# Re-ordering of the first two hidden-layer trips across GpSimd, ScalarE and VectorE (weight rounding, hidden halves and their hi/lo splits)

A Trainium2 kernel in raw Bass, reviewed for correctness before it was run.

## The reference

~~~python
import numpy as np
import jax
import jax.numpy as jnp
def _softmax(x, axis=-1):
    return jax.nn.softmax(x, axis=axis)
def _gelu(x):
    return jax.nn.gelu(x, approximate=True)
def _silu(x):
    return jax.nn.silu(x)
def _sigmoid(x):
    return jax.nn.sigmoid(x)
def _layernorm(x, axis=-1, eps=1e-05):
    m = jnp.mean(x, axis=axis, keepdims=True)
    v = jnp.var(x, axis=axis, keepdims=True)
    return (x - m) / jnp.sqrt(v + eps)
def _scatter_add(tgt, idx, src, axis=0):
    return tgt.at[idx].add(src)
def _segment_sum(src, seg, n):
    return jax.ops.segment_sum(src, seg, n)
kernel_name = 'mk_cond_resid_d2_seqx_r4_969e3c'
def setup_inputs(seed: int=0):
    np.random.seed(seed)
    _w = jnp.asarray
    def _rec_inputs():
        import jax
        import jax.numpy as jnp
        _rk = jax.random.key(seed)
        x = -0.0005207 + 1.001 * jax.random.normal(jax.random.fold_in(_rk, 1), (2, 1024, 256), jnp.float32)
        _lenS = 1024 - jax.random.randint(jax.random.fold_in(_rk, 7), (2,), 0, max(1, 1024 // 4) + 1, jnp.int32)
        _lenS2 = 1024 - jax.random.randint(jax.random.fold_in(_rk, 8), (2,), 0, max(1, 1024 // 4) + 1, jnp.int32)
        fside_Bx8_0 = jax.random.uniform(jax.random.fold_in(_rk, 11), (2, 8), jnp.float32, 0.0, 0.556406)
        condB_sharedgateprob = jax.random.uniform(jax.random.fold_in(_rk, 12), (2,), jnp.float32, 0.0, 0.794948)
        itok_B_0_2 = jax.random.randint(jax.random.fold_in(_rk, 13), (2,), 0, 3, jnp.int32)
        return (x, fside_Bx8_0, condB_sharedgateprob, itok_B_0_2)
    x, fside_Bx8_0, condB_sharedgateprob, itok_B_0_2 = _rec_inputs()
    def _L0_cond_setup():
        import jax, jax.numpy as jnp
        import numpy as np
        E, B, S, D, F = (8, 2, 256, 256, 1024)
        key = jax.random.key(seed)
        ks = jax.random.split(key, 9)
        sc_d = 1.0 / np.sqrt(D)
        sc_f = 1.0 / np.sqrt(F)
        hidden_states = jax.random.normal(ks[0], (B, S, D), dtype=jnp.float32)
        gating_probs = jax.nn.softmax(jax.random.normal(ks[1], (B, E), dtype=jnp.float32), axis=-1)
        shared_gate_prob = jax.nn.sigmoid(jax.random.normal(ks[2], (B, 1), dtype=jnp.float32))
        Wg = jax.random.normal(ks[3], (E, D, F), dtype=jnp.float32) * sc_d
        Wu = jax.random.normal(ks[4], (E, D, F), dtype=jnp.float32) * sc_d
        Wd = jax.random.normal(ks[5], (E, F, D), dtype=jnp.float32) * sc_f
        Sg = jax.random.normal(ks[6], (D, F), dtype=jnp.float32) * sc_d
        Su = jax.random.normal(ks[7], (D, F), dtype=jnp.float32) * sc_d
        Sd = jax.random.normal(ks[8], (F, D), dtype=jnp.float32) * sc_f
        return {'hidden_states': hidden_states, 'gating_probs': gating_probs, 'shared_gate_prob': shared_gate_prob, 'Wg': Wg, 'Wu': Wu, 'Wd': Wd, 'Sg': Sg, 'Su': Su, 'Sd': Sd}
    _L0_cond_all = _L0_cond_setup()
    _L0_cond_in = {k: v for k, v in _L0_cond_all.items() if k in ('Wg', 'Wu', 'Wd', 'Sg', 'Su', 'Sd')}
    del _L0_cond_all
    def _L1_cond_setup():
        import jax, jax.numpy as jnp
        import numpy as np
        NEG_INF = -1e+30
        key = jax.random.key(seed)
        k1, k2, k3, k4, k5 = jax.random.split(key, 5)
        B, S, D, A = (16, 256, 256, 64)
        hidden = jax.random.normal(k1, (B, S, D), dtype=jnp.float32)
        W1 = jax.random.normal(k2, (D, A), dtype=jnp.float32) / np.sqrt(D)
        b1 = jax.random.normal(k3, (A,), dtype=jnp.float32) * 0.01
        v = jax.random.normal(k4, (A,), dtype=jnp.float32) / np.sqrt(A)
        prompt_type_ids = jax.random.randint(k5, (B,), 0, 3, dtype=jnp.int32)
        return {'hidden': hidden, 'W1': W1, 'b1': b1, 'v': v, 'prompt_type_ids': prompt_type_ids}
    _L1_cond_all = _L1_cond_setup()
    _L1_cond_in = {k: v for k, v in _L1_cond_all.items() if k in ('W1', 'b1', 'v')}
    del _L1_cond_all
    return {'x': x, 'fside_Bx8_0': fside_Bx8_0, 'condB_sharedgateprob': condB_sharedgateprob, 'itok_B_0_2': itok_B_0_2, 'L0_cond_Wg': _L0_cond_in['Wg'], 'L0_cond_Wu': _L0_cond_in['Wu'], 'L0_cond_Wd': _L0_cond_in['Wd'], 'L0_cond_Sg': _L0_cond_in['Sg'], 'L0_cond_Su': _L0_cond_in['Su'], 'L0_cond_Sd': _L0_cond_in['Sd'], 'L1_cond_W1': _L1_cond_in['W1'], 'L1_cond_b1': _L1_cond_in['b1'], 'L1_cond_v': _L1_cond_in['v']}
def reference(x, fside_Bx8_0, condB_sharedgateprob, itok_B_0_2, L0_cond_Wg, L0_cond_Wu, L0_cond_Wd, L0_cond_Sg, L0_cond_Su, L0_cond_Sd, L1_cond_W1, L1_cond_b1, L1_cond_v):
    import jax
    import jax.numpy as jnp
    def _L0_cond_ref(hidden_states, gating_probs, shared_gate_prob, Wg, Wu, Wd, Sg, Su, Sd):
        import jax, jax.numpy as jnp
        import numpy as np
        E, B, S, D, F = (8, 2, 256, 256, 1024)
        h = hidden_states
        g = jnp.einsum('bsd,edf->ebsf', h, Wg)
        u = jnp.einsum('bsd,edf->ebsf', h, Wu)
        expert_outs = jnp.einsum('ebsf,efd->ebsd', jax.nn.silu(g) * u, Wd)
        expert_output = jnp.einsum('be,ebsd->bsd', gating_probs, expert_outs)
        shared = jnp.einsum('bsf,fd->bsd', jax.nn.silu(h @ Sg) * (h @ Su), Sd)
        sg = shared_gate_prob[:, :, None]
        return (1.0 - sg) * expert_output + sg * shared
    def _L1_cond_ref(hidden, W1, b1, v, prompt_type_ids):
        import jax, jax.numpy as jnp
        import numpy as np
        NEG_INF = -1e+30
        B, S, D = hidden.shape
        attn_in = jnp.tanh(jnp.einsum('bsd,da->bsa', hidden, W1) + b1)
        scores = jnp.einsum('bsa,a->bs', attn_in, v)
        idx = jnp.arange(S)
        j = idx[:, None]
        l = idx[None, :]
        prefix_m = l <= j
        postfix_m = l >= j
        cloze_m = l != j
        pt = prompt_type_ids[:, None, None]
        mask = jnp.where(pt == 0, prefix_m[None], jnp.where(pt == 1, postfix_m[None], cloze_m[None]))
        masked_scores = jnp.where(mask, scores[:, None, :], NEG_INF)
        p = jax.nn.softmax(masked_scores, axis=-1)
        cnt = jnp.sum(mask, axis=-1).astype(hidden.dtype)
        pooled = jnp.einsum('bjl,bld->bjd', p, hidden) / cnt[..., None]
        return pooled
    x = x + _L0_cond_ref(x, fside_Bx8_0, condB_sharedgateprob[:, None], L0_cond_Wg, L0_cond_Wu, L0_cond_Wd, L0_cond_Sg, L0_cond_Su, L0_cond_Sd)
    x = x + _L1_cond_ref(x, L1_cond_W1, L1_cond_b1, L1_cond_v, itok_B_0_2)
    return x
_drawn_inputs = setup_inputs
def setup_inputs(seed=0):
    import zlib
    import numpy as np
    out = dict(_drawn_inputs(seed))
    spreads = {}
    factors = {'L1_cond_W1': 19.605, 'L1_cond_b1': 64.0, 'L1_cond_v': 38.561}
    for name, (base, spread) in spreads.items():
        noise = np.random.default_rng([zlib.crc32(name.encode()), seed]).standard_normal(out[name].shape)
        drawn = base * np.exp(spread * noise) if base else spread * noise
        out[name] = jnp.asarray(drawn.astype(out[name].dtype))
    for name, factor in factors.items():
        out[name] = (out[name] * factor).astype(out[name].dtype)
    return out
~~~

## The kernel before

This version passed the check below.

Parts that the change does not touch are left out, as marked.

~~~python
from contextlib import ExitStack
from math import prod
import concourse.bass as bass
from concourse import mybir
F32 = mybir.dt.float32
F32R = mybir.dt.float32r
I32 = mybir.dt.int32
ALU = mybir.AluOpType
ACT = mybir.ActivationFunctionType
AX_X = mybir.AxisListType.X
P = 128
BANK = 512
NEG_INF = -1e30
XQ = {1: 0, 2: 1, 7: 2, 6: 3, 4: 4, 5: 5, 3: 6}
WQ = {1: 0, 2: 1, 3: 2, 5: 3, 7: 4, 6: 5, 4: 6}
NP = 7
def cond_resid_kernel(nc, x, fside, shared_gate, prompt_type, Wg, Wu, Wd, Sg, Su, Sd, W1, b1, v, out):
    B, S, D = x.shape
    E, _, F = Wg.shape
    A = W1.shape[1]
    KD = D // P
    NT = S // BANK
    NJ = S // P
    NEXP = E + 1
    FT = F // P
    PAIR = 2
    LAG = 2
    HB = LAG + 1
    WR = 3
    DR = 3
    DN = 8
    RAWS = 2
    RAWD = 3
    JB = BANK // D
    NB = NJ // JB
    PIECE = 2
    CUT = 32
    XA = D + 2
    LANES = (0, 32, 64, 96)
    LANE = 32
    uses = [(e, f) for e in range(NEXP) for f in range(FT)]
    NU = len(uses)
    groups = [(b, n, n == 0, n == NU - 1) for b in range(B) for n in range(NU)]
    NG = len(groups)
# ... lines 45 to 47 left out
    SPS = NU // PAIR - 1
    KEEP = 3
# ... lines 50 to 52 left out
    with ExitStack() as ctx:
# ... lines 54 to 61 left out
        def bank(name):
            return ctx.enter_context(nc.psum_tensor(name, [P, BANK], F32))
        def banks(name, n):
            return ctx.enter_context(nc.psum_tensor(name, [P, n, BANK], F32))
        def sem(name):
            return ctx.enter_context(nc.semaphore(name))
# ... lines 68 to 105 left out
        LIES = {"a11": [(5, 6)], "s3": [(7, 8)], "s2": [(14, 17)],
# ... lines 107 to 190 left out
        wq_kept = nc.dram_tensor("wq_kept", [NU, P, 2, NP, P], F32, kind="Internal").ap()
        wd_kept = nc.dram_tensor("wd_kept", [NU // PAIR, P, 2, DN, P], F32, kind="Internal").ap()
# ... lines 193 to 244 left out
        silu1_done = sem("silu1_done")
        h_done = [sem(f"h_done{t}") for t in range(NT)]
        h_hi_done = [sem(f"h_hi_done{t}") for t in range(NT)]
        h_split = [sem(f"h_split{t}") for t in range(NT)]
# ... lines 249 to 290 left out
        HEAD = 2
        BLOCKS = ("blkmax", "diag", "before", "after")
        JOINS = ("bias", "max1", "max2")
        CARRIED = ("carg", "earg", "cmax")
        MAXIMA = ("neg", "negr", "negl", "neg0", "neg1")
        dve_steps(0, *BLOCKS, *CARRIED, *JOINS, *MAXIMA[:4], "parg0", "neg1", "parg1", "ediag")
        dve_steps(1, *BLOCKS, *JOINS, *CARRIED, *MAXIMA[:3], "ediag")
        FINISHED = tuple(tuple(f"{n}{j}" for n in ("den", "rden")) for j in range(0, NJ, HEAD))
# ... lines 299 to 304 left out
        ADD_AT = end_of_b[0] + LAG + 1
# ... lines 306 to 309 left out
        COL = e_ps[:, 0:NJ]
        ROW = [ps[:, 0:P] for ps in (g_ps, acc[0][NT - 1])]
        BLK = [ps[:, 0:NJ] for ps in (e_ps, acc[1][NT - 1])]
        MAXB = [[e_ps, e_ps], [acc[d][NT - 1] for d in range(KD)]]
        SUM = [ps[:, 0:XA] for ps in (v_ps[0], g_ps)]
        POOLED_PAIR = [acc_of[0], v_both]
        POOLED = [acc[0][0], acc[1][0], *v_ps]
# ... lines 317 to 321 left out
        ABOUT = {"a11": 0, "a12": 2, "s4": 3, "s1": 4, "s3": 5, "s2": 6, "a22": 7}
        P_BANK = {"a11": acc[0][0][:], "s3": acc[1][0][:], "s2": acc[0][1][:]}
        TURN = acc[1][1][:]
        LAST = [[g_ps[:], v_ps[0]], [acc[0][1], e_ps[:]]]
        ATT = [e_ps, acc[0][0]]
        TURNS = ("a22", "a12", "s1", "s4")
# ... lines 328 to 332 left out
        FIRST_TURN, LAST_TURN = NU + 2, NG - 1
# ... lines 334 to 338 left out
        CONST_STEPS = 1 + 2 * NT + 2 + 4 + 2 + 1 + 3 + 1 + 1 + 1 + 1 + 6 + 3 + 3 + B * (2 + 4 + 6 + 3)
        SQ = {5: 0, 7: 1, 6: 2, 3: 3}
        X1_AT = 20
        BLOCK = {1: (0, 0), 2: (0, 1), 4: (1, 1)}
        ROUNDED = ((1, 2, 4, 7, 6, 5, 3), (1, 2, 7, 6, 4, 5, 3))
        COPIED = (1, 4, 2)
# ... lines 345 to 348 left out
        def x_source(b, q):
            if q in SQ:
                return sum_of(b, q)
            t, k = BLOCK[q]
            return xT[:, b, k, t * BANK:(t + 1) * BANK] if b else acc[k][t][:]
        def h_of(t, i):
            return h1[:] if t else v_ps[i % 2][:]
        block = ctx.enter_context(nc.Block())
        def load_w(queue, m, w, tiles, rows, sem):
# ... lines 358 to 362 left out
        def load_gu(queue, m):
            g, u = (Wg, Wu) if uses[m * PAIR][0] < E else ([Sg], [Su])
            load_w(queue, m, g, range(PAIR), slice(1, 3), staged_g[m % RAWS])
            load_w(queue, m, u, range(PAIR), slice(0, 4, 3), staged_u[m % RAWS])
        def load_d(queue, m):
            e, f = uses[m * PAIR]
            d = Wd[e] if e < E else Sd
            queue.dma_start(raw_d[m % RAWD][:, 0:PAIR * KD, :].rearrange("p (j k) d -> p j (k d)", k=KD),
                            d[f * P:(f + PAIR) * P, :].rearrange("(j p) d -> p j d", p=P)).then_inc(staged_d[m % RAWD], 16)
# ... lines 372 to 378 left out
        def _(sp):
# ... lines 380 to 401 left out
            for n in range(NU):
                m = n // PAIR + RAWS
                sp.wait_ge(gu_split, n + 1)
                if n % PAIR == PAIR - 1 and m < NU // PAIR:
                    load_gu(sp, m)
                sp.dma_start(wq_kept[n], wq[:, n % WR].bitcast(F32)).then_inc(wq_stored[n % WR], 16)
                if n == 1:
                    load_d(sp, 2)
                if 4 <= n < 4 + P // CUT:
                    for k in range(KD):
                        load_x_cut(sp, k, n - 4)
                if n % PAIR == 0 and n // PAIR >= KEEP:
                    keep_d(n // PAIR - KEEP)
            def fetch_d(p):
                k = SP0 + p
                if p < DR:
                    sp.wait_ge(wd_stored[k % DR], (SP0 - 1 - k % DR) // DR * 16 + 16)
                    sp.wait_ge(down_done[1], (k - DR + 1) * PAIR)
                else:
                    q = "s4" if (p - DR) % 2 else "a12"
                    sp.wait_ge(c_used[q], p - DR + 1)
                sp.dma_start(wd[:, k % DR].bitcast(F32), wd_kept[p]).then_inc(wd_fetched[k % DR], 16)
            for n in range(NU):
                i = NU + n
                k = i // PAIR - KEEP
                if n % PAIR == 0 and k < NU // PAIR:
                    keep_d(k)
                sp.wait_ge(wq_stored[i % WR], (NU - 1 - i % WR) // WR * 16 + 16)
                sp.wait_ge(p_done[3], i - WR + 1)
                sp.dma_start(wq[:, i % WR].bitcast(F32), wq_kept[n]).then_inc(wq_fetched[i % WR], 16)
                if n % PAIR == 0 and n:
                    fetch_d(n // PAIR - 1)
            fetch_d(SPS)
# ... lines 435 to 440 left out
        def _(pool):
# ... lines 442 to 461 left out
            def combine(s, cols):
# ... lines 463 to 467 left out
                t_made(nc.gpsimd.tensor_tensor(w[:, 7, :], w[:, 2, :], w[:, 6, :], ALU.subtract))
            def split_d(n):
                if n == 0:
                    pool.wait_ge(staged_d[0], 16)
# ... lines 472 to 551 left out
            def mask_of(b):
                one = slice(b, b + 1)
                const(nc.gpsimd.tensor_scalar(cnt[:, b, :], pos[:], cnt_slope[:, one], cnt_rest[:, one],
                                              ALU.mult, ALU.add))
                const(nc.gpsimd.tensor_scalar(mask[:, b, :], ident[:], w_self[:, one], None, ALU.mult))
                for m, w in ((before, w_before), (after, w_after)):
                    const(nc.gpsimd.tensor_scalar(mask_part[:], m[:], w[:, one], None, ALU.mult))
                    const(nc.gpsimd.tensor_tensor(mask[:, b, :], mask[:, b, :], mask_part[:], ALU.add))
            def block_masks(b):
                one = slice(b, b + 1)
                for m, one_way, other_way in ((blk_mask, blk_before, blk_after), (blk_mask_to, blk_after, blk_before)):
                    const(nc.gpsimd.tensor_scalar(m[:, b, :], one_way[:], w_before[:, one], None, ALU.mult))
                    const(nc.gpsimd.tensor_scalar(blk_part[:], other_way[:], w_after[:, one], None, ALU.mult))
                    const(nc.gpsimd.tensor_tensor(m[:, b, :], m[:, b, :], blk_part[:], ALU.add))
            def mask_ends(b):
                for m in (mask[:, b, :], blk_mask[:, b, :], blk_mask_to[:, b, :]):
                    const(nc.gpsimd.tensor_scalar(m, m, 1.0, -NEG_INF, ALU.subtract, ALU.mult))
            def make_gates():
                pool.wait_ge(gates_loaded, 2 * 16)
                nc.gpsimd.tensor_scalar(sg_rest[:], sg[:], -1.0, 1.0, ALU.mult, ALU.add).then_inc(gate_step, 1)
                nc.gpsimd.tensor_copy(gates[:, :, E:NEXP], sg[:].unsqueeze(2)).then_inc(gate_step, 1)
                pool.wait_ge(gate_step, 2)
                nc.gpsimd.tensor_tensor(gates[:, :, 0:E], probs[:], sg_rest[:].unsqueeze(2).broadcast_to([P, B, E]),
                                        ALU.mult).then_inc(gate_step, 1)
            combine_pair(0)
            for n in range(NU):
                if n % PAIR == 0 and n + PAIR < NU:
                    combine_pair(n // PAIR + 1)
                if n == 0:
                    make_gates()
                if n < PAIR:
                    split_d(n)
                if n == 0:
                    hi, lo = weights(PAIR)
                    pool.wait_ge(gu_hi_done, PAIR + 1)
                    pool.wait_ge(gu_split, PAIR)
                    nc.gpsimd.tensor_tensor(lo[:], raw[:, 1, 1:8, 0:P], hi[:].bitcast(F32), ALU.subtract).then_inc(gu_split, 1)
                k = n // PAIR - 1
                if n % PAIR == 0:
                    if k >= 1:
                        rest_d(k)
                    if k >= 1:
                        rest_td(k - 1)
                elif k >= 0:
                    sums_d(k)
            last = NU // PAIR - 1
            rest_d(last)
            rest_td(last - 1)
            sums_d(last)
            rest_td(last)
            def rest_carry(b, n):
                half, rows = slice(n * BANK, (n + 1) * BANK), slice(LANES[2], LANES[2] + LANE)
                pool.wait_ge(carry_rounded, b * NT + n + 1)
                nc.gpsimd.tensor_tensor(carry_r[b][rows, half], carry[b][rows, half],
                                        carry_r[b][rows, half].bitcast(F32), ALU.subtract).then_inc(carry_done, 1)
            def sums_h(p):
                i = NU + p * PAIR
                pool.wait_ge(h_done[1], i + 1)
                pool.wait_ge(h_done[0], i + 1)
                if p:
                    pool.wait_ge(c_split["s2"], p)
                    pool.wait_ge(sum_made["s4"], p)
                nc.gpsimd.tensor_tensor(s3[:], a_own[:], a21[p % 2][:], ALU.subtract).then_inc(sum_made["s3"], 1)
                pool.wait_ge(sum_made["s3"], p + 1)
                pool.wait_ge(h_done[1], i + 2)
                nc.gpsimd.tensor_tensor(a21[p % 2][:], a21[p % 2][:], a_own[:], ALU.add).then_inc(sum_made["s1"], 1)
                pool.wait_ge(c_split["s3"], p + 1)
                nc.gpsimd.tensor_tensor(s3[:], a_own[:], s3[:], ALU.subtract).then_inc(sum_made["s2"], 1)
                pool.wait_ge(sum_made["s2"], p + 1)
                pool.wait_ge(h_done[0], i + 2)
                pool.wait_ge(c_split["a12"], p + 1)
                nc.gpsimd.tensor_tensor(a12[:], a12[:], s3[:], ALU.subtract).then_inc(sum_made["s4"], 1)
# ... lines 624 to 677 left out
        def _(act):
# ... lines 679 to 688 left out
            def round_x(b, q):
                if q in SQ:
                    act.wait_ge(s_done[b], SQ[q] + 1)
                elif b == 0:
                    act.wait_ge(xT_done, BLOCK[q][0] * KD + BLOCK[q][1] + 1)
                else:
                    act.wait_ge(x_turned, BLOCK[q][1] * NT + BLOCK[q][0] + 1)
                nc.scalar.activation(xs_hi[b][:, XQ[q], :], x_source(b, q), ACT.Copy).then_inc(xs_hi_done[b], 1)
            def round_w(n):
                act.wait_ge(t_step, 3 * (n // PAIR + 2 if n >= PAIR else n + 1))
                if n >= WR:
                    act.wait_ge(p_done[3], n - WR + 1)
                    act.wait_ge(wq_stored[n % WR], n // WR * 16)
                s, j = n // PAIR % RAWS, n % PAIR
                part = slice(2 if n == 1 else 0, NP)
                nc.scalar.activation(weights(n)[0][:, part, :], raw[:, s, 1 + part.start:8, j * P:(j + 1) * P],
                                     ACT.Copy).then_inc(gu_hi_done, 1)
# ... lines 706 to 716 left out
            def seed(i):
                act.wait_ge(p_done[1], i + 1)
                if i >= NU + 2:
                    act.wait_ge(h_done[0], i - 1)
                elif i >= 2:
                    act.wait_ge(h_split[0], i - 1)
# ... lines 723 to 725 left out
            def gate_first(i):
                act.wait_ge(p_done[2], i + 1)
                if i >= 2:
                    act.wait_ge(h_done[0], i - 1)
                nc.scalar.activation(silu0[:, i % 2, :], g_ps[:], ACT.Silu).then_inc(silu0_done, 1)
            def keep_p7(i):
                act.wait_ge(p_done[7], i + 1)
                if i:
                    act.wait_ge(up1_done, i)
                nc.scalar.activation(p7_sb[:], e_ps[:], ACT.Copy).then_inc(p7_copied, 1)
            def keep_v(i):
                act.wait_ge(p_done[6], i + 1)
                if i:
                    act.wait_ge(gate1_done, i)
                nc.scalar.activation(v_part[:], v_ps[i % 2][:], ACT.Copy).then_inc(v_copied, 1)
            def gate_second(i):
                act.wait_ge(gate1_done, i + 1)
                if i:
                    act.wait_ge(h_done[1], i)
                nc.scalar.activation(silu1[:], gate1[:], ACT.Silu).then_inc(silu1_done, 1)
            def round_h(t, i):
                act.wait_ge(h_done[t], i + 1)
                if i >= HB:
                    act.wait_ge(down_done[t], i - HB + 1)
                nc.scalar.activation(h_hi[t][:, i % HB, :], h_of(t, i), ACT.Copy).then_inc(h_hi_done[t], 1)
            def round_c(q, p):
# ... lines 752 to 759 left out
                elif q in ("a12", "s1", "s4"):
                    act.wait_ge(down_done[1], NU if (q, p) in (("s1", 0), ("s4", 0)) else NU - 2)
                i = NU + p * PAIR
                if q == "a11":
                    act.wait_ge(h_done[0], i + 1)
                    src = a_own
                elif q == "a12":
                    act.wait_ge(h_done[0], i + 2)
                    src = a12
                elif q == "a22":
                    act.wait_ge(h_done[1], i + 2)
                    src = a_own
                elif p == SPS:
                    act.wait_ge(h_done[1], i + 1)
                    src = a21[p % 2]
                else:
                    act.wait_ge(sum_made[q], p + 1)
                    src = {"s1": a21[p % 2], "s2": s3, "s3": s3, "s4": a12}[q]
# ... lines 778 to 807 left out
            def exp_carry(b, blocks):
                act.wait_ge(dve_l1, DVE_L1["bias", b])
                for j in blocks:
                    n, at = j * P // BANK, slice(j * P % BANK, j * P % BANK + P)
                    src = carry[b][:, j * P:(j + 1) * P]
                    if b == 0:
                        act.wait_ge(max_copied, n + 1)
                    else:
                        act.wait_ge(max_done, b * NT + n + 1)
                        src = MAXB[b][n][:, at]
# ... lines 818 to 839 left out
                elif k in (6, 7):
                    copy_max(k - 6)
            def second_bank(k):
                if k == 1:
                    copy_row(0)
                elif k in (2, 3):
                    copy_x1(0, k - 1)
            round_x(0, 1)
            round_x(0, 2)
            act.wait_ge(xs_split[0], 1)
            copy_xT(0, BLOCK[1])
            copy_xT(0, BLOCK[4])
            act.wait_ge(xs_split[0], 2)
            copy_xT(0, BLOCK[2])
            seed(0)
            round_x(0, 4)
            round_x(0, 7)
            act.wait_ge(staged_g[0], 16)
            nc.scalar.activation(weights(1)[0][:, 0:2, :], raw[:, 0, 1:3, P:PAIR * P], ACT.Copy).then_inc(gu1_hi_done, 1)
            gate_first(0)
            round_x(0, 6)
            act.wait_ge(s_done[0], SQ[6] + 1)
            round_x(0, 5)
            keep_p7(0)
            round_x(0, 3)
            keep_v(0)
            round_w(1)
            ROUND_X1 = {X1_AT + 8 + 2 * k: (q,) for k, q in enumerate(ROUNDED[1])}
            for i in range(NU):
                seed(i + 1)
                gate_second(i)
                if i == 0:
                    round_w(2)
                gate_first(i + 1)
                if i == 1:
                    round_w(3)
                round_h(1, i)
                keep_p7(i + 1)
                round_h(0, i)
                keep_v(i + 1)
                if i in round_at and i:
                    round_w(round_at[i])
                for q in ROUND_X1.get(i, ()):
                    round_x(1, q)
                if i % PAIR:
                    round_td(i // PAIR)
                elif i:
                    round_d(i // PAIR)
            def even(i, p):
                if p:
                    round_c("s1", p - 1)
                    round_c("s2", p - 1)
                seed(i + 1)
                gate_second(i)
                first_bank(L1_STEP.get(i))
                if p:
                    round_c("s4", p - 1)
                gate_first(i + 1)
                if p == SPS:
                    round_c("s3", p)
                keep_p7(i + 1)
                round_c("a11", p)
                keep_v(i + 1)
                second_bank(L1_STEP.get(i))
            def odd(i, p):
                if p < SPS:
                    round_c("s3", p)
                if i + 1 < NG:
                    seed(i + 1)
                if p == SPS:
# ... lines 910 to 915 left out
                if i + 1 < NG:
                    keep_p7(i + 1)
                round_c("a12", p)
                if i + 1 < NG:
                    keep_v(i + 1)
            for p in range(SPS + 1):
                even(NU + p * PAIR, p)
# ... lines 923 to 946 left out
        def _(dve):
# ... lines 948 to 950 left out
            def combine_x(b, q):
# ... lines 952 to 956 left out
                if q == 5:
                    ins = nc.vector.scalar_tensor_tensor(out=dst, in0=a21 if b else acc[0][1][:], scalar=-1.0, in1=a22,
                                                         op0=ALU.mult, op1=ALU.subtract)
                elif q == 7:
                    ins = nc.vector.tensor_tensor(dst, a11, a21 if b else acc[0][1][:], ALU.subtract)
                elif q == 6:
                    dve.wait_ge(s_done[b], SQ[5] + 1)
                    ins = nc.vector.scalar_tensor_tensor(out=dst, in0=sum_of(b, 5), scalar=-1.0, in1=a11,
                                                         op0=ALU.mult, op1=ALU.subtract)
                else:
                    dve.wait_ge(s_done[b], SQ[6] + 1)
                    ins = nc.vector.tensor_tensor(dst, a12, sum_of(b, 6), ALU.subtract)
# ... lines 969 to 973 left out
            def rest_x(b, q):
                dve.wait_ge(xs_hi_done[b], ROUNDED[b].index(q) + 1)
                if b == 0 and q == 4:
                    dve.wait_ge(xT_copied, COPIED.index(q) + 1)
                nc.vector.tensor_tensor(xs_lo[b][:, XQ[q], :], x_source(b, q),
                                        xs_hi[b][:, XQ[q], :].bitcast(F32), ALU.subtract).then_inc(xs_split[b], 1)
            def rest_w(n):
                dve.wait_ge(gu_hi_done, n + 1)
                if n == PAIR + 1:
                    dve.wait_ge(gu_split, n)
                hi, lo = weights(n)
                s, j = n // PAIR % RAWS, n % PAIR
                part = slice(2 if n == 1 else 0, NP)
                nc.vector.tensor_tensor(lo[:, part, :], raw[:, s, 1 + part.start:8, j * P:(j + 1) * P],
                                        hi[:, part, :].bitcast(F32), ALU.subtract).then_inc(gu_split, 1)
# ... lines 989 to 993 left out
            combine_x(0, 5)
            dve.wait_ge(xT_own, 1)
            combine_x(0, 7)
            combine_x(0, 6)
            rest_x(0, 7)
            dve.wait_ge(xs_hi_done[0], ROUNDED[0].index(6) + 1)
            dve.wait_ge(xT_copied, COPIED.index(2) + 1)
            combine_x(0, 3)
            for q in (6, 4):
                rest_x(0, q)
            dve.wait_ge(gu1_hi_done, 1)
            nc.vector.tensor_tensor(weights(1)[1][:, 0:2, :], raw[:, 0, 1:3, P:PAIR * P],
                                    weights(1)[0][:, 0:2, :].bitcast(F32), ALU.subtract).then_inc(gu1_split, 1)
            rest_x(0, 5)
            COMBINE_X1 = {X1_AT + 2 * k: (q,) for k, q in enumerate(SQ)}
            TURN_X1 = {X1_AT - 8 + 2 * k * NT + 2 * t: (k, t) for k in range(KD) for t in range(NT)}
            REST_X1 = {X1_AT + 9 + 2 * k: (q,) for k, q in enumerate(ROUNDED[1])}
            def gate_of(i):
                b, n = groups[i][:2]
                e = uses[n][0]
                return gates[:, b, e:e + 1]
            def second_gate(i):
                dve.wait_ge(p_done[4], i + 1)
                dve.wait_ge(v_copied, i + 1)
                if i:
                    dve.wait_ge(silu1_done, i)
                nc.vector.tensor_tensor(gate1[:], e_ps[:], v_part[:], ALU.add).then_inc(gate1_done, 1)
            def second_up(i):
                dve.wait_ge(p_done[5], i + 1)
                dve.wait_ge(p7_copied, i + 1)
                nc.vector.tensor_tensor(up1[:], v_ps[i % 2][:], p7_sb[:], ALU.add).then_inc(up1_done, 1)
            def hidden_second(i):
                dve.wait_ge(silu1_done, i + 1)
                dve.wait_ge(up1_done, i + 1)
                if i >= NU:
                    r, p = i - NU, (i - NU) // PAIR
                    if i == NU:
                        dve.wait_ge(gu_split, NU)
                        dve.wait_ge(d_split, NU)
                        dve.wait_ge(td_split, NU // PAIR)
                    if r % PAIR == 0:
                        dst = a21[p % 2]
                        if p >= 2:
                            dve.wait_ge(c_split["s1"], p - 1)
                    else:
                        dst = a_own
                        dve.wait_ge(c_split["a11"], p + 1)
                        if p < SPS:
                            dve.wait_ge(sum_made["s3"], p + 1)
                else:
                    dst = h1
                    if i:
                        dve.wait_ge(h_split[1], i)
                    else:
                        dve.wait_ge(gate_step, 3)
                nc.vector.scalar_tensor_tensor(out=dst[:], in0=silu1[:], scalar=gate_of(i), in1=up1[:],
                                               op0=ALU.mult, op1=ALU.mult).then_inc(h_done[1], 1)
            def hidden_first(i):
                dve.wait_ge(silu0_done, i + 1)
                dve.wait_ge(p_done[3], i + 1)
                if i < NU:
                    dst = v_ps[i % 2][:]
                else:
                    r, p = i - NU, (i - NU) // PAIR
                    if r % PAIR == 0:
                        dst = a_own[:]
                        if p:
                            dve.wait_ge(c_split["a22"], p)
                            dve.wait_ge(sum_made["s2"], p)
                    else:
                        dst = a12[:]
                        if p:
                            dve.wait_ge(c_split["s4"], p)
                nc.vector.scalar_tensor_tensor(out=dst, in0=silu0[:, i % 2, :], scalar=gate_of(i),
                                               in1=v_ps[i % 2][:], op0=ALU.mult, op1=ALU.mult).then_inc(h_done[0], 1)
            def rest_c(q, p):
                src = {"a11": a_own, "a22": a_own, "a12": a12, "s1": a21[p % 2], "s2": s3,
                       "s3": a21[p % 2] if p == SPS else s3, "s4": a12}[q]
                hi, lo = home(q, p)
                dve.wait_ge(c_hi_done[q], p + 1)
                nc.vector.tensor_tensor(lo, src[:], hi.bitcast(F32), ALU.subtract).then_inc(c_split[q], 1)
            def empty(i):
                if i < FIRST_TURN or i > LAST_TURN:
                    return
                q, pairs = turn_of(i)
                dst = into(q, 1)
                dve.wait_ge(c_used[q], pairs[-1] + 1)
                if q == "s4":
                    dve.wait_ge(x_less, 1)
                nc.vector.tensor_tensor(dst, TURN, dst, ALU.add).then_inc(emptied, 1)
            def rest_h(t, i):
                dve.wait_ge(h_hi_done[t], i + 1)
                nc.vector.tensor_tensor(h_lo[t][:, i % HB, :], h_of(t, i), h_hi[t][:, i % HB, :].bitcast(F32),
                                        ALU.subtract).then_inc(h_split[t], 1)
            def add_acc(t, i):
                b = groups[i][0]
                half = slice(t * BANK, (t + 1) * BANK)
                dve.wait_ge(down_done[t], NU + (PAIR if b else 0))
                if b:
                    dve.wait_ge(joined, 3)
                    dve.wait_ge(res_step, 4)
                    dve.wait_ge(emptied, LAST_TURN - FIRST_TURN + 1)
                for d in range(KD):
                    nc.vector.tensor_tensor(xT[:, b, d, half], LAST[t][d] if b else acc[d][t][:], xT[:, b, d, half],
                                            ALU.add).then_inc(acc_read[t], 1)
            counted = [0]
# ... lines 1100 to 1157 left out
            def prob_args(b, n):
                dve.wait_ge(max_done, b * NT + n + 1)
                if b == 0:
                    dve.wait_ge(max_copied, n + 1)
                else:
                    dve.wait_ge(carry_exp, b * NJ + (n + 1) * BANK // P)
                k = BANK // P
# ... lines 1165 to 1189 left out
                    step_done(f"rden{j}", b, nc.vector.reciprocal(rden[:, b, two], den[:, b, two]))
                    after_step(f"rden{j}", b)
                    for i in range(HEAD):
                        nc.vector.scalar_tensor_tensor(out=x2[:, b, j + i, :], in0=pair[:, i, 0:D],
                                                       scalar=rden[:, b, j + i:j + i + 1], in1=x1[b][:, j + i, 0:D],
                                                       op0=ALU.mult, op1=ALU.add).then_inc(out_done, 1)
            def second_layer(k):
                if k == 1:
                    dve.wait_ge(const_step, CONST_STEPS)
                    block_maxima(0)
                elif k == 2:
                    maxima_beside(0)
                elif k == 3:
                    max_joins(0)
                elif k == 4:
                    negative_maxima(0)
                elif k in (5, 6):
                    spread_out(0, k - 5)
            def second_layer_bank(k):
                if k == 3:
                    carried_maxima(0)
                elif k in (6, 7):
                    prob_args(0, k - 6)
            for i in range(NU):
                second_gate(i)
                if i == 0:
                    rest_x(0, 3)
                second_up(i)
                if i == 0:
                    rest_w(1)
                hidden_second(i)
                if i >= NT and i - 1 in round_at:
                    rest_w(round_at[i - 1])
                hidden_first(i)
                if i == 1:
                    rest_w(3)
                rest_h(1, i)
                rest_h(0, i)
                if i in TURN_X1:
                    turn_x(*TURN_X1[i])
                for q in COMBINE_X1.get(i, ()):
                    combine_x(1, q)
                for q in REST_X1.get(i, ()):
                    rest_x(1, q)
            def even(i, p):
                second_gate(i)
                if i == ADD_AT:
                    add_acc(1, end_of_b[0])
                empty(i - 1)
                second_up(i)
                hidden_second(i)
                second_layer_bank(L1_STEP.get(i))
                if p == 0:
                    c12, c22 = into("s4", 1), into("s1", 1)
                    nc.vector.tensor_tensor(c12, c12, c22, ALU.subtract).then_inc(x_less, 1)
                else:
                    rest_c("s1", p - 1)
                    rest_c("s2", p - 1)
                hidden_first(i)
                if p:
                    rest_c("s4", p - 1)
                if p == SPS:
                    rest_c("s3", p)
                rest_c("a11", p)
                second_layer(L1_STEP.get(i))
            def odd(i, p):
                second_gate(i)
                empty(i - 1)
                second_up(i)
                hidden_second(i)
                if p == 0:
                    add_acc(0, end_of_b[0])
                rest_c("s3", p)
                hidden_first(i)
                rest_c("a22", p)
                rest_c("a12", p)
            def last_odd(i, p):
                second_gate(i)
                second_up(i)
                hidden_second(i)
                empty(i - 1)
                dve.wait_ge(p1_kept, 1)
                dve.wait_ge(c_used["s2"], SPS)
                nc.vector.tensor_tensor(res[:], P_BANK["s2"], res[:], ALU.add).then_inc(res_step, 1)
                hidden_first(i)
                dve.wait_ge(c_used["s3"], SPS)
                dve.wait_ge(res_step, 1)
# ... lines 1277 to 1309 left out
        def _(pe):
            def transpose_x(t):
                n = NJ // NT
                for k in range(KD):
                    for j in range(n):
                        if k == 0 and j % PIECE == 0:
                            pe.wait_ge(x_loaded[(t * n + j) // PIECE], 16)
                        mm = nc.tensor.transpose(acc[k][t][:, j * P:(j + 1) * P],
# ... lines 1318 to 1333 left out
            def gate_start(i):
# ... lines 1335 to 1338 left out
                elif i < NU:
                    pe.wait_ge(gu_split, i + 1)
                else:
                    pe.wait_ge(wq_fetched[i % WR], ((i - NU) // WR + 1) * 16)
                if i:
                    pe.wait_ge(silu0_done, i)
                if i - 2 in bank_users and bank_users[i - 2][1]:
                    pe.wait_ge(*bank_users[i - 2][1])
                product(1, i, g_ps, True)
# ... lines 1348 to 1369 left out
            def down(t, i):
                b, n, first, end = groups[i]
                pe.wait_ge(d_split, n + 1)
                if first and b == 0:
                    pe.wait_ge(xs_split[0], NP)
                    pe.wait_ge(xT_own, 1)
# ... lines 1376 to 1387 left out
            def own_sum(q, p):
                if p == 0:
                    pe.wait_ge(acc_read[1 if q == "s2" else 0], KD)
                down_sum(q, p, P_BANK[q], p == 0, p == SPS - 1)
            def turn_sum(i):
                q, pairs = turn_of(i)
                if i == FIRST_TURN:
                    pe.wait_ge(acc_read[1], KD)
                else:
                    pe.wait_ge(emptied, i - FIRST_TURN)
                for p in pairs:
                    down_sum(q, p, TURN, p == pairs[0], p == pairs[-1])
            def last_down(f, t):
                k, q = SP0 + SPS, (("a11", "s3"), ("a12", "a22"))[f][t]
                if f == 0 and t == 0:
                    pe.wait_ge(wd_fetched[k % DR], (SPS // DR + 1) * 16)
                    pe.wait_ge(silu0_done, NG)
                    pe.wait_ge(h_done[0], NG - 1)
                elif f == 0:
                    pe.wait_ge(res_step, 1)
# ... lines 1408 to 1411 left out
                for d in range(KD):
                    w = f * KD + d
                    mm = three_pass(LAST[t][d], wd[:, k % DR, 0, w], wd[:, k % DR, 1, w], *home(q, SPS),
                                    f == 0 and d == 1, f == 1)
                mm.then_inc(down_done[t], 1)
            def attn(b):
                for t in range(NT):
                    pe.wait_ge(acc_read[t], KD * (b + 1))
                    for k in range(KD):
                        mm = nc.tensor.matmul(ATT[b][:], W1_sb[:, k, (1 - t) * A:(1 - t) * A + P],
                                              xT[:, b, k, t * BANK:(t + 1) * BANK], start=t == 0 and k == 0,
                                              stop=t == NT - 1 and k == KD - 1, skip_group_check=True)
                mm.then_inc(attn_done, 1)
            def score_cols(b):
# ... lines 1426 to 1450 left out
            def transpose_x1(b, *banks):
                for n in banks:
                    if b == 0 and n >= 2:
                        pe.wait_ge(x1_copied, n - 1)
                    elif n == 2:
# ... lines 1456 to 1502 left out
            def first_bank(k):
                if k is not None and k != 5:
                    pe.wait_ge(gate1_done, L1_AT + L1_EVERY * k + 1)
                if k == 0:
# ... lines 1507 to 1537 left out
            for i in range(NG):
# ... lines 1539 to 1545 left out
                if i >= NU + LAG:
                    p = (i - NU) // PAIR - 1
                    if i % PAIR == 0:
                        own_sum("a11", p)
                        own_sum("s3", p)
                    else:
                        own_sum("s2", p)
                elif i >= LAG:
# ... lines 1554 to 1595 left out
_INS = ["x", "fside_Bx8_0", "condB_sharedgateprob", "itok_B_0_2", "L0_cond_Wg", "L0_cond_Wu", "L0_cond_Wd",
        "L0_cond_Sg", "L0_cond_Su", "L0_cond_Sd", "L1_cond_W1", "L1_cond_b1", "L1_cond_v"]
def kernel(**inputs):
# ... lines 1599 to 1603 left out
    for name in _INS:
        a = np.ascontiguousarray(inputs[name])
        arrays[f"in_{name}"] = a
        args.append(nc.dram_tensor(f"in_{name}", a.shape, mybir.dt.from_np(a.dtype), kind="ExternalInput").ap())
    args.append(nc.dram_tensor("out_x", inputs["x"].shape, F32, kind="ExternalOutput").ap())
# ... lines 1609 to 1611 left out
~~~

## The change

The change shortens the pipeline's start. During the first `PAIR` trips VectorE makes the first hidden half before the second, and puts the second half's remainder off to the next trip, after `second_up`. ScalarE rounds in the matching order and rounds weight tile 3 right after `seed(2)`. GpSimd finishes the remainder of weight tile 2 before it splits the first down-projection tile, so the tensor engine gets its third use earlier. From trip 2 on, apart from one carried-over `rest_h(1, 1)`, the old order stands.

~~~diff
--- before.py
+++ after.py
@@ -578,15 +578,15 @@
                 if n % PAIR == 0 and n + PAIR < NU:
                     combine_pair(n // PAIR + 1)
                 if n == 0:
                     make_gates()
-                if n < PAIR:
-                    split_d(n)
                 if n == 0:
                     hi, lo = weights(PAIR)
                     pool.wait_ge(gu_hi_done, PAIR + 1)
                     pool.wait_ge(gu_split, PAIR)
                     nc.gpsimd.tensor_tensor(lo[:], raw[:, 1, 1:8, 0:P], hi[:].bitcast(F32), ALU.subtract).then_inc(gu_split, 1)
+                if n < PAIR:
+                    split_d(n)
                 k = n // PAIR - 1
                 if n % PAIR == 0:
                     if k >= 1:
                         rest_d(k)
@@ -866,18 +866,24 @@
             round_w(1)
             ROUND_X1 = {X1_AT + 8 + 2 * k: (q,) for k, q in enumerate(ROUNDED[1])}
             for i in range(NU):
                 seed(i + 1)
+                if i == 1:
+                    round_w(3)
                 gate_second(i)
                 if i == 0:
                     round_w(2)
                 gate_first(i + 1)
-                if i == 1:
-                    round_w(3)
-                round_h(1, i)
-                keep_p7(i + 1)
-                round_h(0, i)
-                keep_v(i + 1)
+                if i < PAIR:
+                    keep_p7(i + 1)
+                    round_h(0, i)
+                    keep_v(i + 1)
+                    round_h(1, i)
+                else:
+                    round_h(1, i)
+                    keep_p7(i + 1)
+                    round_h(0, i)
+                    keep_v(i + 1)
                 if i in round_at and i:
                     round_w(round_at[i])
                 for q in ROUND_X1.get(i, ()):
                     round_x(1, q)
@@ -1020,8 +1026,10 @@
                 nc.vector.tensor_tensor(gate1[:], e_ps[:], v_part[:], ALU.add).then_inc(gate1_done, 1)
             def second_up(i):
                 dve.wait_ge(p_done[5], i + 1)
                 dve.wait_ge(p7_copied, i + 1)
+                if 1 <= i <= PAIR:
+                    dve.wait_ge(h_done[1], i)
                 nc.vector.tensor_tensor(up1[:], v_ps[i % 2][:], p7_sb[:], ALU.add).then_inc(up1_done, 1)
             def hidden_second(i):
                 dve.wait_ge(silu1_done, i + 1)
                 dve.wait_ge(up1_done, i + 1)
@@ -1048,8 +1056,10 @@
                         dve.wait_ge(gate_step, 3)
                 nc.vector.scalar_tensor_tensor(out=dst[:], in0=silu1[:], scalar=gate_of(i), in1=up1[:],
                                                op0=ALU.mult, op1=ALU.mult).then_inc(h_done[1], 1)
             def hidden_first(i):
+                if i == 0:
+                    dve.wait_ge(gate_step, 3)
                 dve.wait_ge(silu0_done, i + 1)
                 dve.wait_ge(p_done[3], i + 1)
                 if i < NU:
                     dst = v_ps[i % 2][:]
@@ -1216,14 +1226,21 @@
                     rest_x(0, 3)
                 second_up(i)
                 if i == 0:
                     rest_w(1)
+                elif i <= PAIR:
+                    rest_h(1, i - 1)
+                    if i == 1:
+                        rest_w(3)
+                if i < PAIR:
+                    hidden_first(i)
+                    hidden_second(i)
+                    rest_h(0, i)
+                    continue
                 hidden_second(i)
-                if i >= NT and i - 1 in round_at:
+                if i - 1 in round_at:
                     rest_w(round_at[i - 1])
                 hidden_first(i)
-                if i == 1:
-                    rest_w(3)
                 rest_h(1, i)
                 rest_h(0, i)
                 if i in TURN_X1:
                     turn_x(*TURN_X1[i])
~~~

## The check

The check is the build for the chip, then a run in the instruction-level simulator with its race detector on. The run must end, and the outputs must be finite and agree with the reference within bounds. The ways it can end:

A. it passes
B. a data race: two accesses to the same memory (SBUF, PSUM or DRAM) that nothing orders, a PSUM bank conflict among them
C. a semaphore race: a wait that different increments can meet, or an increment or clear that is not ordered with a wait and can change what the wait sees
D. deadlock or hang: instructions wait on each other for ever, whether the build finds the cycle, the simulator stops, or the run times out
E. NaN or inf turns up in an output or on the way
F. wrong values: finite, but they differ from the reference by more than the check allows
G. a read of memory that was never written or still holds another tile's data, or an access out of bounds
H. the build refuses the kernel: no space, an operand or instruction that the hardware rules do not allow, or a check of the builder such as low-precision accumulation
I. the chip stops the program with an error

## The review, before the run

Constants: NU = 72, PAIR = 2, NT = 2, WR = 3, HB = 3, LAG = 2. Arithmetic and operands are unchanged, so the risk lies in ordering.

**Deadlock, trip 0.** VectorE now runs `second_gate(0)`, `rest_x(0,3)`, `second_up(0)`, `rest_w(1)`, `hidden_first(0)`, `hidden_second(0)`, `rest_h(0,0)`.
- ScalarE runs `seed(1)`, `gate_second(0)`, `round_w(2)`, `gate_first(1)`, `keep_p7(1)`, `round_h(0,0)`, `keep_v(1)`, `round_h(1,0)`.
- `rest_h(0,0)` needs `round_h(0,0)`, which sits behind `keep_p7(1)`. That needs `p_done[7]` ≥ 2 and `up1_done` ≥ 1, and both follow from VectorE work already issued.

**Deadlock, trip 1.** `rest_w(3)` now precedes `hidden_first(1)` and waits `gu_hi_done` ≥ 4 and `gu_split` ≥ 3.
- `round_w(3)` follows only `seed(2)`, which needs `p_done[1]` ≥ 3 and `h_split[0]` ≥ 1.
- The use-2 product needs `silu0_done` ≥ 2 (ScalarE trip 0) and `gu_split` ≥ 3 (GpSimd). Use 1 ends on `second_up(1)`, which precedes `rest_w(3)`. No cycle.
- `round_w(3)` also waits `p_done[3]` ≥ 1 and `wq_stored[0]` ≥ 16, both from use 0.

**GpSimd.** The tile-2 remainder waits `gu_hi_done` ≥ 3 and `gu_split` ≥ 2, that is `round_w(2)` and `rest_w(1)`. Nothing upstream of those visibly needs `split_d(0)`. `d_split` is first consumed by `down` of use 0, in tensor trip 2. `make_gates` still precedes both.

**Down products.** `down(1,0)` in tensor trip 2 needs `rest_h(1,0)`, now in VectorE trip 1 behind `second_up(1)`; that needs use-1 products. `down(1,1)` in tensor trip 3 needs `rest_h(1,1)` in VectorE trip 2, behind use-2 products. Safe with LAG = 2.

**up1 (single buffer).** Formerly `rest_h(1, i)` kept `second_up(i+1)` behind `hidden_second(i)`. That is now supplied by `if 1 <= i <= PAIR: dve.wait_ge(h_done[1], i)`. At i = 3, `rest_h(1,2)` at the end of trip 2 does it again. The range is exact.

**h1 (single buffer).** `hidden_second(i)` waits `h_split[1]` ≥ i. Trip 1 has `rest_h(1,0)` before it, trip 2 has `rest_h(1,1)`, trip 3 has `rest_h(1,2)`. ScalarE's read is covered because `rest_h` waits `h_hi_done[1]`.

**silu1, gate1, p7_sb, v_part, silu0.** Each keeps its own guard: `h_done[1]`, `silu1_done`, `up1_done`, `gate1_done`, `h_done[0]`. None depends on which hidden half comes first.

**v_ps banks.** `hidden_first(i)` still waits `p_done[3]`. `seed(2)` and `seed(3)` wait `h_split[0]` ≥ 1 and ≥ 2, given by `rest_h(0,0)` and `rest_h(0,1)`. ScalarE's read precedes VectorE's remainder read through `h_hi_done[0]`. No two engines meet in one bank.

**Gates.** `hidden_first(0)` is now the first reader and gained `dve.wait_ge(gate_step, 3)`.

**Counts.** `h_split[0]`, `h_split[1]`, `h_hi_done[t]` and `h_done[t]` each get one increment per use, in order. `gu_hi_done` stays in order for tiles 1, 2, 3 and later. `gu_split` number 3 is GpSimd's, and `rest_w(3)` waits for it before making number 4. `continue` also skips the X1 tables, whose first key is 12. Dropping `i >= NT` changes nothing, since trips 0 and 1 never reach that line.

**Weight slots.** Tile 3 reuses slot 0 after `p_done[3]` ≥ 1 and the store's semaphore. `raw[1]` is refilled only after `gu_split` ≥ 4.

**Numerics and memory.** Same operations, no new tile, no new shape.

**Least trust.** The moved `split_d(0)` and ScalarE's `round_td(0)` at i = 1, whose bodies are not shown. A hidden dependency of tile 2's path on the down-weight split would be a cycle, but none is visible.

Chances: A 86%, B 4%, C 2%, D 5%, E 0.5%, F 1%, G 0.5%, H 0.5%, I 0.5%.
Forecast: A.

## The result

The version passed the check. It also gave the right result on a Trainium2 chip.

## An earlier try

An earlier version of this change failed with a data race:

~~~text
RaceCondition: Single-core race (core 0)
READ(gates_109) without proper synchronization with prior op WRITE(gates_109) which is Pool instruction #24, but this READ is only synchronized with Pool instructions through #18.
Prior Instruction I-884 :  PL TensorTensor wait:S[gate_step]>=2 out=[dt.float32@gates_109_set:[[18, 128], [9, 2], [1, 8]]] in=[dt.float32@probs_106_set:[[16, 128], [1, 16]], dt.float32@sg_rest_108_set:[[2, 128], [1, 2], [0, 8]]] op=AluOpType.mult  update:S[gate_step]++1
Current Instruction I-6209 : DVE TensorScalarPtr wait:S[p3_done]>=1 out=[dt.float32@v_both_set:[[1024, 128], [1, 512]]] in=[dt.float32@silu0_62_set:[[1024, 128], [1, 512]], dt.float32@gates_109_set:[[18, 128], [1, 1]], dt.float32@v_both_set:[[1024, 128], [1, 512]]] op0=AluOpType.mult reverse0=False op1=AluOpType.mult reverse1=False apply_transpose=False is_tensor_scalar_addr=False is_scalar_tensor_tensor=True is_tensor_tensor_scan=False negate_second_output=False  update:S[h_done0]++1
~~~

From that version to this one:

~~~diff
--- before.py
+++ after.py
@@ -1021,18 +1021,20 @@
             def second_gate(i):
                 dve.wait_ge(p_done[4], i + 1)
                 dve.wait_ge(v_copied, i + 1)
                 if i:
                     dve.wait_ge(silu1_done, i)
                 nc.vector.tensor_tensor(gate1[:], e_ps[:], v_part[:], ALU.add).then_inc(gate1_done, 1)
             def second_up(i):
                 dve.wait_ge(p_done[5], i + 1)
                 dve.wait_ge(p7_copied, i + 1)
+                if 1 <= i <= PAIR:
+                    dve.wait_ge(h_done[1], i)
                 nc.vector.tensor_tensor(up1[:], v_ps[i % 2][:], p7_sb[:], ALU.add).then_inc(up1_done, 1)
             def hidden_second(i):
                 dve.wait_ge(silu1_done, i + 1)
                 dve.wait_ge(up1_done, i + 1)
                 if i >= NU:
                     r, p = i - NU, (i - NU) // PAIR
                     if i == NU:
                         dve.wait_ge(gu_split, NU)
                         dve.wait_ge(d_split, NU)
@@ -1049,18 +1051,20 @@
                 else:
                     dst = h1
                     if i:
                         dve.wait_ge(h_split[1], i)
                     else:
                         dve.wait_ge(gate_step, 3)
                 nc.vector.scalar_tensor_tensor(out=dst[:], in0=silu1[:], scalar=gate_of(i), in1=up1[:],
                                                op0=ALU.mult, op1=ALU.mult).then_inc(h_done[1], 1)
             def hidden_first(i):
+                if i == 0:
+                    dve.wait_ge(gate_step, 3)
                 dve.wait_ge(silu0_done, i + 1)
                 dve.wait_ge(p_done[3], i + 1)
                 if i < NU:
                     dst = v_ps[i % 2][:]
                 else:
                     r, p = i - NU, (i - NU) // PAIR
                     if r % PAIR == 0:
                         dst = a_own[:]
                         if p:
~~~

## Which parts matter

Each of these was run through the same check:

- the change without its part at lines 582 to 583 (from `if n < PAIR:`) of the kernel before: failed with a data race ("RaceCondition: Single-core race (core 0) / WRITE(wd_58) without proper synchronization with prior op READ(wd_58) which is Pool instruction #26, but this WRITE is only synchronized with Pool instructions through #25. / Prior Instruction I-888 :  PL TensorTensor wait:S[d_hi_done]>=1 out=[dt.float32r@wd_58_set+1024:[[6144, 128], [1, 256]]] in=[dt.float32@raw_d0_70_set:[[1024, 128], [1, 256]], dt.float32@wd_58_set:[[6144, 128], [1, 256]]] op=AluOpType.subtract  update:S[d_split]++1")
- the change without its part at lines 1024 to 1024 (from `nc.vector.tensor_tensor(up1[:], v_ps[i % 2][:], p7_sb[:], ALU.add).the`) of the kernel before: failed with a data race ("RaceCondition: Single-core race (core 0) / WRITE(up1_67) without proper synchronization with prior op READ(up1_67) which is DVE instruction #19, but this WRITE is only synchronized with DVE instructions through #18. / Prior Instruction I-6214 : DVE TensorScalarPtr wait:S[gate_step]>=3 out=[dt.float32@h1_74_set:[[512, 128], [1, 512]]] in=[dt.float32@silu1_63_set:[[512, 128], [1, 512]], dt.float32@gates_109_set:[[18, 128], [1, 1]], dt.float32@up1_67_set:[[512, 128], [1, 512]]] op0=AluOpType.mult reverse0=False op1=AluOpType.mult reverse1=False apply_transp")
- the change without its part at lines 1052 to 1225 (from `dve.wait_ge(silu0_done, i + 1)`) of the kernel before: passed the check

## Why

It holds because two orders that the old VectorE sequence gave for free are now given by explicit waits. The runs show that both were needed.

**gates.** GpSimd writes `gates` in `make_gates`, whose third increment makes `gate_step` 3. In trip 0 the old order ran `hidden_second(0)` first, and its `dve.wait_ge(gate_step, 3)` covered every later reader on VectorE. The new order puts `hidden_first(0)` in front. The earlier try had no wait there and failed. The late reader is the instruction with `wait:S[p3_done]>=1`, which is `hidden_first(0)`. It was synchronised only through Pool #18, while the write was Pool #24. The version here adds `if i == 0: dve.wait_ge(gate_step, 3)` to `hidden_first`. Later trips run after that wait on the same engine.

**up1.** This is one buffer, written by `second_up` and read by `hidden_second`. Formerly `rest_h(1, 0)` stood before `second_up(1)`. It waits on ScalarE's `round_h(1, 0)`, which waits `h_done[1]` ≥ 1.

Now `rest_h(1, 0)` comes after `second_up(1)`. The other waits before that write do not help: `p7_copied` ≥ 2 and `v_copied` ≥ 2 come from `keep_p7(1)` and `keep_v(1)`, which ScalarE now runs before `round_h(1, 0)`. Of the two hidden halves, `rest_h(0, 0)` proves only the first, `h_done[0]` ≥ 1.

The run without the added wait reported exactly this race. The earlier reader waits `S[gate_step]>=3` and writes `h1`, so it is `hidden_second(0)`, DVE #19. The write was synchronised only through #18, which by code order should be `hidden_first(0)`. The line `if 1 <= i <= PAIR: dve.wait_ge(h_done[1], i)` closes it.

Trip 2 has the same shape, since `rest_h(1, 1)` follows `second_up(2)`. From trip 3 on, `rest_h(1, i - 1)` is back in front. A narrower range was not run.

**rest_w(3) and round_w(3).** VectorE's `rest_w(3)` stands in trip 1 before `hidden_first(1)` and `rest_h(0, 1)`. ScalarE's `round_w(3)` stands behind `seed(2)`, which needs `h_split[0]` ≥ 1, given by `rest_h(0, 0)` in trip 0. So it can run. Behind `seed(3)`, which needs `h_split[0]` ≥ 2, it would have waited on work that stands after `rest_w(3)`, a cycle (reasoned, not run).

**h1.** `hidden_second(i)` waits `h_split[1]` ≥ i, and `rest_h(1, i - 1)` stands before it in trips 1 and 2.

**What the other two runs say.** Leaving out the part at lines 582 to 583 restores the old `split_d` call while the new one stays, so `split_d(n)` runs twice. The race on `wd_58` fits the second call overwriting what the first still reads; the writing instruction is cut off in the message. That run does not test the place of `split_d`.

Leaving out lines 1052 to 1225 removes both the new VectorE order and the gate wait, and it passes. So ScalarE's new order works with either VectorE order, and the VectorE re-ordering is not needed for right values. It does not show the gate wait to be spare, because the reader that needs it early is gone too.

**Not settled.** Not run: the gate wait removed alone, the GpSimd move alone, the ScalarE order alone. The order between `second_up`'s read of `v_ps` and `hidden_first`'s write there partly rests on tensor-engine lines that are left out. No run shows whether the start became shorter.

## On a chip

The kernel also gave the right result on a Trainium2 chip, but that is one result, and a missing wait can stay hidden when the timing is kind. The Trainium skill's page on VectorE reports, from measurement on trn2, that with no semaphore between two consecutive VectorE ops a read of the first one's result can be stale. That is a read after a write; the order on `up1` is a write after a read, with other instructions between, which that measurement does not cover. Nothing shown says what either missing wait would have done on the chip.

## The review in hindsight

The forecast was right, and the two steps that decided it are the ones the runs confirm. For `up1` the review named what the old order had supplied: "Formerly `rest_h(1, i)` kept `second_up(i+1)` behind `hidden_second(i)`", and it matched the added wait to trips 1 and 2. For the gates it saw that "`hidden_first(0)` is now the first reader and gained `dve.wait_ge(gate_step, 3)`". The earlier try failed on the second of these, and the run without the `up1` wait failed on the first.

One step was thin. For the `v_ps` banks the review noted that `hidden_first(i)` still waits `p_done[3]`. It did not say that in trips 0 and 1 `hidden_first` has moved ahead of the `up1_done` wait in `hidden_second`, which used to stand between `second_up`'s read of that bank and `hidden_first`'s write to it. The order must then come through the tensor engine's wait before product 3, in lines left out above. The passing check supports it, but the review did not mark it as open.

## What to carry to other kernels

When two instructions on one engine change places, list every wait that stood in the instruction now coming later, and ask which other instructions leaned on it. Check that the new first reader of a value still has the wait, in itself or before it, as the gates race showed. For a single buffer, find what orders the old read before the next write, even on the same engine, as the `up1` race showed. When a run leaves out the removal half of a moved call and keeps the insertion, the call runs twice, so a failure there is no test of the new place.
